# On-chip normalisation and projection of attention output extended from the last unit to three late units

A Trainium2 kernel in Tile, reviewed for correctness before it was run.

## The reference

~~~python
import numpy as np
import jax
import jax.numpy as jnp
def _softmax(x, axis=-1):
    return jax.nn.softmax(x, axis=axis)
def _gelu(x):
    return jax.nn.gelu(x, approximate=True)
def _silu(x):
    return jax.nn.silu(x)
def _sigmoid(x):
    return jax.nn.sigmoid(x)
def _layernorm(x, axis=-1, eps=1e-05):
    m = jnp.mean(x, axis=axis, keepdims=True)
    v = jnp.var(x, axis=axis, keepdims=True)
    return (x - m) / jnp.sqrt(v + eps)
def _scatter_add(tgt, idx, src, axis=0):
    return tgt.at[idx].add(src)
def _segment_sum(src, seg, n):
    return jax.ops.segment_sum(src, seg, n)
kernel_name = 'mk_seq_preln_d1_jaxref_r4_86b858'
def setup_inputs(seed: int=0):
    np.random.seed(seed)
    _w = jnp.asarray
    def _L0_attn_setup():
        import math
        import jax, jax.numpy as jnp
        import numpy as np
        N_EMBD = 256
        N_HEAD = 16
        HEAD_DIM = N_EMBD // N_HEAD
        def alibi_slopes(n_heads):
            start = 2.0 ** (-2.0 ** (-(math.log2(n_heads) - 3)))
            return np.array([start * start ** i for i in range(n_heads)], dtype=np.float32)
        key = jax.random.key(seed)
        k1, k2, k3 = jax.random.split(key, 3)
        B, T, C = (2, 512, N_EMBD)
        x = jax.random.normal(k1, (B, T, C), dtype=jnp.float32)
        w_attn = jax.random.normal(k2, (3 * C, C), dtype=jnp.float32) * (1.0 / math.sqrt(C))
        w_proj = jax.random.normal(k3, (C, C), dtype=jnp.float32) * (1.0 / math.sqrt(C))
        return {'x': x, 'w_attn': w_attn, 'w_proj': w_proj}
    _L0_attn_in = _L0_attn_setup()
    def _L0_ffn_setup():
        import jax, jax.numpy as jnp
        import numpy as np
        H = 16
        E = 8
        EPS = 1e-05
        def _layernorm(x, g, b):
            mu = jnp.mean(x, axis=-1, keepdims=True)
            var = jnp.mean(jnp.square(x - mu), axis=-1, keepdims=True)
            return (x - mu) * jax.lax.rsqrt(var + EPS) * g + b
        key = jax.random.key(seed)
        T, B, C = (256, 8, 256)
        ks = jax.random.split(key, 12)
        s = 0.02
        return {'x': jax.random.normal(ks[0], (T, B, C), jnp.float32), 'in_proj_w': jax.random.normal(ks[1], (3 * C, C), jnp.float32) * s, 'in_proj_b': jnp.zeros((3 * C,), jnp.float32), 'out_w': jax.random.normal(ks[2], (C, C), jnp.float32) * s, 'out_b': jnp.zeros((C,), jnp.float32), 'ln1_g': jnp.ones((C,), jnp.float32), 'ln1_b': jnp.zeros((C,), jnp.float32), 'router_w': jax.random.normal(ks[3], (E, C), jnp.float32) * s, 'router_b': jnp.zeros((E,), jnp.float32), 'w1': jax.random.normal(ks[4], (E, C, C), jnp.float32) * s, 'b1': jnp.zeros((E, C), jnp.float32), 'w2': jax.random.normal(ks[5], (E, C, C), jnp.float32) * s, 'b2': jnp.zeros((E, C), jnp.float32), 'ln2_g': jnp.ones((C,), jnp.float32), 'ln2_b': jnp.zeros((C,), jnp.float32)}
    _L0_ffn_in = _L0_ffn_setup()
    _d = {'L0_attn_x': _L0_attn_in['x'], 'L0_attn_w_attn': _L0_attn_in['w_attn'], 'L0_attn_w_proj': _L0_attn_in['w_proj'], 'L0_ffn_in_proj_w': _L0_ffn_in['in_proj_w'], 'L0_ffn_in_proj_b': _L0_ffn_in['in_proj_b'], 'L0_ffn_out_w': _L0_ffn_in['out_w'], 'L0_ffn_out_b': _L0_ffn_in['out_b'], 'L0_ffn_ln1_g': _L0_ffn_in['ln1_g'], 'L0_ffn_ln1_b': _L0_ffn_in['ln1_b'], 'L0_ffn_router_w': _L0_ffn_in['router_w'], 'L0_ffn_router_b': _L0_ffn_in['router_b'], 'L0_ffn_w1': _L0_ffn_in['w1'], 'L0_ffn_b1': _L0_ffn_in['b1'], 'L0_ffn_w2': _L0_ffn_in['w2'], 'L0_ffn_b2': _L0_ffn_in['b2'], 'L0_ffn_ln2_g': _L0_ffn_in['ln2_g'], 'L0_ffn_ln2_b': _L0_ffn_in['ln2_b']}
    _x0 = _d['L0_attn_x']
    _d['L0_attn_x'] = jax.random.normal(jax.random.fold_in(jax.random.key(seed), 1), (4, 1024, 256), dtype=_x0.dtype)
    del _x0
    return _d
def reference(L0_attn_x, L0_attn_w_attn, L0_attn_w_proj, L0_ffn_in_proj_w, L0_ffn_in_proj_b, L0_ffn_out_w, L0_ffn_out_b, L0_ffn_ln1_g, L0_ffn_ln1_b, L0_ffn_router_w, L0_ffn_router_b, L0_ffn_w1, L0_ffn_b1, L0_ffn_w2, L0_ffn_b2, L0_ffn_ln2_g, L0_ffn_ln2_b):
    def _L0_attn_ref(x, w_attn, w_proj):
        import math
        import jax, jax.numpy as jnp
        import numpy as np
        N_EMBD = 256
        N_HEAD = 16
        HEAD_DIM = N_EMBD // N_HEAD
        def alibi_slopes(n_heads):
            start = 2.0 ** (-2.0 ** (-(math.log2(n_heads) - 3)))
            return np.array([start * start ** i for i in range(n_heads)], dtype=np.float32)
        B, T, C = x.shape
        H, D = (N_HEAD, HEAD_DIM)
        qkv = x @ w_attn.T
        q, k, v = jnp.split(qkv, 3, axis=-1)
        q = q.reshape(B, T, H, D).transpose(0, 2, 1, 3)
        k = k.reshape(B, T, H, D).transpose(0, 2, 1, 3)
        v = v.reshape(B, T, H, D).transpose(0, 2, 1, 3)
        att = jnp.einsum('bhqd,bhkd->bhqk', q, k) * (1.0 / math.sqrt(D))
        pos = jnp.arange(T)
        rel = pos[None, :] - pos[:, None]
        slopes = jnp.asarray(alibi_slopes(H))[:, None, None]
        causal = rel <= 0
        bias = jnp.where(causal, slopes * rel, -jnp.inf)
        att = att + bias[None]
        att = jax.nn.softmax(att, axis=-1)
        y = jnp.einsum('bhqk,bhkd->bhqd', att, v)
        y = y.transpose(0, 2, 1, 3).reshape(B, T, C)
        return y @ w_proj.T
    def _L0_ffn_ref(x, in_proj_w, in_proj_b, out_w, out_b, ln1_g, ln1_b, router_w, router_b, w1, b1, w2, b2, ln2_g, ln2_b):
        import jax, jax.numpy as jnp
        import numpy as np
        H = 16
        E = 8
        EPS = 1e-05
        def _layernorm(x, g, b):
            mu = jnp.mean(x, axis=-1, keepdims=True)
            var = jnp.mean(jnp.square(x - mu), axis=-1, keepdims=True)
            return (x - mu) * jax.lax.rsqrt(var + EPS) * g + b
        T, B, C = x.shape
        D = C // H
        qkv = x @ in_proj_w.T + in_proj_b
        q, k, v = jnp.split(qkv, 3, axis=-1)
        q = q.reshape(T, B, H, D)
        k = k.reshape(T, B, H, D)
        v = v.reshape(T, B, H, D)
        scale = 1.0 / np.sqrt(D).astype(np.float32)
        scores = jnp.einsum('tbhd,sbhd->bhts', q, k) * scale
        attn = jax.nn.softmax(scores, axis=-1)
        ctx = jnp.einsum('bhts,sbhd->tbhd', attn, v).reshape(T, B, C)
        attn_out = ctx @ out_w.T + out_b
        h = _layernorm(x + attn_out, ln1_g, ln1_b)
        flat = h.reshape(-1, C)
        logits = flat @ router_w.T + router_b
        probs = jax.nn.softmax(logits, axis=-1)
        _, top_i = jax.lax.top_k(probs, 2)
        assign = jnp.max(top_i, axis=-1)
        out = jnp.zeros_like(flat)
        for e in range(E):
            he = jax.nn.gelu(flat @ w1[e].T + b1[e], approximate=False)
            oe = he @ w2[e].T + b2[e]
            out = jnp.where((assign == e)[:, None], oe, out)
        moe_out = out.reshape(T, B, C)
        return _layernorm(h + moe_out, ln2_g, ln2_b)
    x = L0_attn_x
    x = x + _L0_attn_ref(_layernorm(x, axis=-1), L0_attn_w_attn, L0_attn_w_proj)
    x = x + _L0_ffn_ref(_layernorm(x, axis=-1), L0_ffn_in_proj_w, L0_ffn_in_proj_b, L0_ffn_out_w, L0_ffn_out_b, L0_ffn_ln1_g, L0_ffn_ln1_b, L0_ffn_router_w, L0_ffn_router_b, L0_ffn_w1, L0_ffn_b1, L0_ffn_w2, L0_ffn_b2, L0_ffn_ln2_g, L0_ffn_ln2_b)
    return x
~~~

## The kernel before

This version passed the check below.

Parts that the change does not touch are left out, as marked.

~~~python
import math
from contextlib import ExitStack
import concourse.bass as bass
import concourse.tile as tile
from concourse import mybir
from concourse._compat import with_exitstack
F32 = mybir.dt.float32
BF16 = mybir.dt.bfloat16
I32 = mybir.dt.int32
AF = mybir.ActivationFunctionType
ALU = mybir.AluOpType
AX = mybir.AxisListType
PSUM = bass.MemoryType.PSUM
P = 128
B, T, C = 4, 1024, 256
H, D, E = 16, 16, 8
S = 32
G = H // 4
NT = T // P
CC = C // P
QC = 512
EPS = 1e-5
W = 256
PC = W // P
NC = T // W
VD = D + 1
VS = (H - 1) * VD + S + 1
FIRST = (0, 1, 2, 3, 4, 5)
N_COLUMNS = NT * B
N_FIRST = -(-(len(FIRST) * B * P - (E - 1) * (P - 1)) // P)
N_TILES = N_COLUMNS + E - 2
NOWHERE = 1 << 20
STEEP = -400.0
MASKED = -1e30
LEAST, MOST = 1e-15, 1e15
X_BUFS = 10
N_PROBS = 7
TURNED = 2
EARLY = 0
N_OWN = 4
N_GIVEN = 18
N_W1 = 3
HELD_BACK = 5
TILE = (("PE", 2.6), ("DVE", 1.7), ("ACT", 1.9), ("POOL", 2.3))
TILE_HALF, LAG, COPIED, FIRST_BY, W1_THERE, LOAD_W2 = 1.3, 0.2, 1.0, 0.1, 22.0, 10.0
KQ_BUFS = 2
D_SLOT = 10.0
SWITCH, COLUMN, EXP_AT_ALL, EXP, READ = 0.2, 1 / 600, 0.17, 1 / 1200, 0.7
AHEAD, EARLY_BY, ROOT, OF_D = 1.0, 0.2, 1.4, 0.35
SUMS_BY, INVERTED_BY, Y_BY, DIVIDED_BY, PROJECTED_BY = 7.0, 14.0, 18.0, 29.0, 31.0
EXP_ZERO = -126 * math.log(2.0)
IDENT, MASK_Q, MASK_K, K_ROWS, SLOPES, Q_ROW, IOTA, EARLIER = (
    0, P, 2 * P, 3 * P, 3 * P + T, 3 * P + T + G, 3 * P + T + G + 1, 3 * P + T + G + 1 + E,
)
N_CONST = EARLIER + E * E
B_IN, B_OUT, G1, B1, G2, B2, RB = 0, 3 * C, 4 * C, 5 * C, 6 * C, 7 * C, 8 * C
N_ROWS = 8 * C + E
@with_exitstack
def general_layer(ctx: ExitStack, tc: tile.TileContext, x, wq, wk, wv, wp, w_in, w_out, w_r,
               w1, b1, w2, b2, rows, consts, pick, out):
    nc = tc.nc
    pool = lambda name, bufs, **k: tc.tile_pool(name=name, bufs=bufs, **k)
    keep = ctx.enter_context(pool("keep", 1))
    small = ctx.enter_context(pool("small", 4))
    con = keep.tile([P, N_CONST], F32, tag="con", name="con")
    xs = [keep.tile([P, NT, C], F32, tag=f"x{b}", name=f"x{b}") for b in range(B)]
# ... lines 67 to 73 left out
    def load(name, src, shape, engine=nc.sync, into=keep):
        t = into.tile(shape, F32, tag=name, name=name)
# ... lines 76 to 91 left out
    bf = keep.tile([P, 3 * P], BF16, tag="bf", name="bf")
# ... lines 93 to 95 left out
    pick_bf = keep.tile([E, E * P], BF16, tag="pick_bf", name="pick_bf")
    nc.vector.tensor_copy(pick_bf, pick_sb)
    eps = keep.tile([P, 1], F32, tag="eps", name="eps")
# ... lines 99 to 101 left out
    def normalised(dst, src, n, name):
        stats = small.tile([P, NT, 6], F32, tag="stats", name=f"stats_{name}")
        mv = small.tile([P, NT, 2], F32, tag="mv", name=f"mv_{name}")
        rstd = small.tile([P, NT], F32, tag="rstd", name=f"rstd_{name}")
# ... lines 106 to 114 left out
    def flipped(dst, src, psum, tag, name, copy):
        for cc in range(CC):
            pt = psum.tile([P, QC], F32, tag=tag, name=f"{name}_{cc}")
# ... lines 118 to 122 left out
    with first as part:
# ... lines 124 to 130 left out
        for n in range(2):
            v = pad.tile([P, NT, H, S], F32, tag=f"v{n}", name=f"v{n}")
# ... lines 133 to 135 left out
            m = pad.tile([P, NT, P], F32, tag=f"low{n}", name=f"low{n}")
# ... lines 137 to 139 left out
        def prepare(b):
            xt = act.tile([P, CC, T], F32, tag="xt", name=f"xt_{b}")
            turned[b] = xt
            for hf in range(2):
                xn = act.tile([P, half, C], F32, tag="xn", name=f"xn_{b}_{hf}")
# ... lines 145 to 153 left out
            for i in range(NT):
                pm = ps_m.tile([P, QC], F32, tag="m", name=f"vp_{b}_{i}")
# ... lines 156 to 166 left out
        def largest(b, g):
            name = f"{b}_{g}"
            xt = turned[b]
            qt = heads.tile([P, T], F32, tag="q", name=f"q_{name}")
            kt = heads.tile([P, T], F32, tag="k", name=f"k_{name}")
            for hf in range(T // QC):
                at = slice(hf * QC, (hf + 1) * QC)
                for w, t in ((wq_sb, qt), (wk_sb, kt)):
                    pm = ps_m.tile([P, QC], F32, tag="m", name=f"qkp_{name}")
# ... lines 176 to 191 left out
            part_low = small.tile([P, 2, NT, 4], F32, tag="part_low", name=f"low_{name}")
            nc.gpsimd.memset(part_low[:, 1, :half], 3e38)
            for i in range(NT):
                for c in range(i // half + 1):
                    own = c == i // half
                    width = (i % half + 1) * P if own else QC
                    for pair in range(2):
                        ps = ps_s.tile([P, 2, QC], F32, tag="s", name=f"sq_{name}")
# ... lines 200 to 220 left out
            for hf in range(2):
                pm = ps_m.tile([P, QC], F32, tag="m", name=f"mp_{name}")
# ... lines 223 to 230 left out
        def attend(b, g, ys):
# ... lines 232 to 234 left out
            for c in range(T // QC):
                n_k = half * (c + 1)
                pv = ps_v.tile([P, QC], F32, tag="v", name=f"pv_{name}")
# ... lines 238 to 245 left out
                for kb in range(n_k):
                    own = kb >= half * c
                    off = (kb - half * c) * P if own else 0
                    for pair in range(2):
                        ps = ps_s.tile([P, 2, QC], F32, tag="s", name=f"sk_{name}")
# ... lines 251 to 260 left out
                        pt = probs.tile([P, 2, QC], F32, tag="p", name=f"p_{name}")
                        nc.scalar.activation(pt[:, :, off:], ps[:, :, off:], AF.Exp)
                        waiting.append((kb, off, pair, pt))
                        if len(waiting) > 2:
                            weigh(*waiting.pop(0))
# ... lines 266 to 268 left out
                yt = act.tile([P, QC], F32, tag="yt", name=f"yt_{name}")
                nc.scalar.copy(yt, pv)
                pm = ps_m.tile([P, 4, 4, S], F32, tag="m", name=f"yp_{name}")
# ... lines 272 to 275 left out
                share = small.tile([P, 4, 4], F32, tag="share", name=f"share_{name}")
# ... lines 277 to 286 left out
        def project(b, ys):
            for c in range(T // QC):
                yc = act.tile([P, CC, QC], F32, tag="yc", name=f"yc_{b}_{c}", bufs=1)
                flipped(yc, ys[c], ps_m, "m", f"ycp_{b}_{c}", nc.vector.tensor_copy)
                for i in range(half):
                    pm = ps_m.tile([P, QC], F32, tag="m", name=f"op_{b}_{c}")
# ... lines 293 to 309 left out
        for b in range(B):
            ys = [
                act.tile([P, half, C], F32, tag="ys", name=f"ys_{b}_{c}", bufs=3)
# ... lines 313 to 320 left out
    with ExitStack() as part:
# ... lines 322 to 327 left out
        w1_sb = wts.tile([P, E, CC, C], F32, tag="w1", name="w1")
        w2_sb = wts.tile([P, E, CC, C], F32, tag="w2", name="w2")
# ... lines 330 to 336 left out
        def front(i):
            st = state[i]
            u = act.tile([P, B, C], F32, tag="u", name=f"u_{i}", bufs=1)
            normalised(lambda t: u[:, t], lambda t: xs[t][:, i], B, f"u_{i}")
            ut = act.tile([P, CC, QC], F32, tag="ut", name=f"ut_{i}")
            flipped(ut, u, ps_t, "t", f"utp_{i}", nc.scalar.copy)
            nc.gpsimd.tensor_tensor(u, u, wide(row(B_OUT)), ALU.add)
            qkv = act.tile([P, B, 3 * C], F32, tag="qkv", name=f"qkv_{i}", bufs=1)
            for t in range(B):
                pq = ps_q.tile([P, 2 * QC], F32, tag="q", name=f"qkvp_{i}_{t}")
# ... lines 347 to 354 left out
            sc = act.tile([P, B, B, H], F32, tag="sc", name=f"sc_{i}")
            for t in range(B):
                pr = act.tile([P, B, C], F32, tag="pr", name=f"pr_{i}_{t}")
# ... lines 358 to 362 left out
            top = small.tile([P, B, H], F32, tag="top", name=f"top_{i}")
# ... lines 364 to 367 left out
            tot = small.tile([P, B, H], F32, tag="tot", name=f"tot_{i}")
# ... lines 369 to 371 left out
            ctx_ = act.tile([P, B, C], F32, tag="ctx", name=f"ctx_{i}", bufs=1)
            for t in range(B):
                pr = act.tile([P, B, C], F32, tag="pr", name=f"pv_{i}_{t}")
# ... lines 375 to 384 left out
            ct = act.tile([P, CC, QC], F32, tag="ut", name=f"ct_{i}")
            flipped(ct, ctx_, ps_t, "t", f"ctp_{i}", nc.scalar.copy)
            for t in range(B):
                pm = ps_t.tile([P, QC], F32, tag="t", name=f"ao_{i}_{t}")
# ... lines 389 to 394 left out
            h = act.tile([P, B, C], F32, tag="h", name=f"h_{i}")
# ... lines 396 to 399 left out
            ht = act.tile([P, CC, QC], F32, tag="ht", name=f"ht_{i}")
            flipped(ht, h, ps_t, "t", f"htp_{i}", nc.scalar.copy)
            pm = ps_t.tile([P, QC], F32, tag="t", name=f"rp_{i}")
# ... lines 403 to 408 left out
            key = small.tile([P, B, E], F32, tag="key", name=f"key_{i}")
            best = small.tile([P, B], F32, tag="best", name=f"best_{i}")
# ... lines 411 to 417 left out
            before = act.tile([P, B, E, E], F32, tag="before", name=f"before_{i}", bufs=1)
            equal = act.tile([P, B, E, E], F32, tag="equal", name=f"equal_{i}", bufs=1)
# ... lines 420 to 428 left out
            rank = small.tile([P, B, E], F32, tag="rank", name=f"rank_{i}")
# ... lines 430 to 434 left out
            hot = small.tile([P, B, E], BF16, tag="hot", name=f"hot_{i}")
            nc.vector.tensor_tensor(hot, iota, each_e(best), ALU.is_equal)
            pm = ps_t.tile([P, QC], F32, tag="t", name=f"hp_{i}")
# ... lines 438 to 441 left out
            hot_t = act.tile([E, QC], F32, tag="hot_t", name=f"hot_t_{i}")
            hot_bf = act.tile([E, QC], BF16, tag="hot_bf", name=f"hot_bf_{i}")
# ... lines 444 to 447 left out
        def experts(i):
# ... lines 449 to 451 left out
            for e in range(E):
                pb = ps_t.tile([P, QC], F32, tag="t", name=f"pick_{i}_{e}")
# ... lines 454 to 456 left out
                he = act.tile([P, CC, QC], F32, tag="he", name=f"he_{i}_{e}", bufs=E)
                for fc in range(CC):
                    ph = ps_h.tile([P, QC], F32, tag="h", name=f"hid_{i}_{e}_{fc}")
# ... lines 460 to 464 left out
                    ge = act.tile([P, QC], F32, tag="ge", name=f"ge_{i}_{e}_{fc}", bufs=3)
                    at = e * CC + fc
                    nc.scalar.activation(ge, ph, AF.Gelu, bias=b1_sb[:, at:at + 1])
                    nc.vector.tensor_tensor(he[:, fc], ge, pb, ALU.mult)
                st["he"].append(he)
                yield
            h = st["h"]
            for t in range(B):
                po = ps_o.tile([P, QC], F32, tag="o", name=f"moe_{i}_{t}")
                for e in range(E):
                    for fc in range(CC):
                        nc.tensor.matmul(
                            po[:, :C], st["he"][e][:, fc, t * P:(t + 1) * P], w2_sb[:, e, fc],
                            start=e == 0 and fc == 0, stop=False,
                        )
                nc.tensor.matmul(
                    po[:, :C], st["hot_t"][:, t * P:(t + 1) * P], b2_sb, start=False, stop=True
                )
                nc.vector.tensor_tensor(h[:, t], h[:, t], po[:, :C], ALU.add)
                yield
            o = act.tile([P, B, C], F32, tag="o", name=f"o_{i}", bufs=1)
# ... lines 486 to 493 left out
            st.clear()
        for _ in front(0):
            pass
        for i in range(NT):
            nxt = front(i + 1) if i + 1 < NT else iter(())
            for n, _ in enumerate(experts(i)):
                if n % 3 == 0:
# ... lines 501 to 522 left out
def fast_layer(ctx: ExitStack, tc: tile.TileContext, odd, x, wq, wk, wv, wp, w_in, w_out, w_r,
# ... lines 524 to 529 left out
    def told(ins, operands):
# ... lines 531 to 533 left out
        for seen, half in mine:
            for other, theirs in seen[1 - half]:
# ... lines 536 to 538 left out
                ):
                    tc.declare_no_dep(ins.ins, other, reason="another bank of the pair")
            seen[half].append((ins.ins, spans))
    nc = Core(tc.nc, told)
    pool = lambda name, bufs, **k: tc.tile_pool(name=name, bufs=bufs, **k)
# ... lines 544 to 546 left out
    xpool = ctx.enter_context(pool("xpool", X_BUFS))
    fact = ctx.enter_context(pool("fact", 1))
    ends = ctx.enter_context(pool("ends", 1))
    ctx.enter_context(tc.manual_schedule())
    attention = ExitStack()
    pad = attention.enter_context(pool("pad", 1))
    act = attention.enter_context(pool("act", 1))
    probs = attention.enter_context(pool("probs", N_PROBS))
    ps_s = attention.enter_context(pool("ps_s", 1, space=PSUM))
    def const(name, shape, dtype=F32, into=keep):
        return into.tile(shape, dtype, tag=name, name=name)
# ... lines 558 to 563 left out
    def pair_of_banks(name):
        half_of.clear()
        n_pairs[0] += 1
        taken.append(n_pairs[0] % 4)
        return ps_s.tile([P, 2, QC], F32, tag=f"s{n_pairs[0] % 4}", name=name)
    def bank(name):
        if tail_banks:
            return tail_banks[0].tile([P, QC], F32, tag="m", name=name)
# ... lines 572 to 574 left out
        halves[pair.tensor.name] = [], []
        half_of.append(pair[:, 1])
        return pair[:, 0]
    batches = [(c, b) for c in range(NC) for b in range(B)]
    units = [(n, 0, PC if n < (NC - 1) * B else 1) for n in range(NC * B)]
    units += [(n, i, 1) for i in range(1, PC) for n in range((NC - 1) * B, NC * B)]
    last_unit = len(units) - 1
    xs = {}
    def load_x(n):
        c, b = batches[n]
        t = xpool.tile([P, PC, C], F32, tag="x", name=f"x_{c}_{b}")
        nc.sync.dma_start(
            t, x[b].rearrange("(n p) c -> p n c", p=P)[:, PC * c:PC * (c + 1)]
        )
        xs[c, b] = t
# ... lines 590 to 593 left out
    slotted = fact.tile([P, 2, CC, G * P], F32, tag="qkv", name="slotted")
# ... lines 595 to 604 left out
    mask = fact.tile([P, P], F32, tag="sc", name="mask")
    nc.scalar.dma_start(mask, consts[:, MASK_Q:MASK_Q + P])
    wp_sb = load("wp", wp, [P, CC, C], into=ends)
    w_in_sb = const("w_in", [P, CC, 3 * C + E])
    nc.sync.dma_start(w_in_sb[:, :, :3 * C], w_in)
# ... lines 610 to 625 left out
    pos = fact.tile([P, T], F32, tag="pr", name="pos", bufs=2)
# ... lines 627 to 631 left out
    nc.gpsimd.tensor_copy(q_pos, pos[:, :W])
    values = [const(f"v{n}", [P, NT, VS], into=pad) for n in range(2)]
    own_e_i = const("own_e_i", [P, 1], I32)
    nc.vector.tensor_single_scalar(own_e_i, number_i, E - 1, op=ALU.bitwise_and)
# ... lines 636 to 641 left out
    nc.vector.tensor_scalar(is_one, number, float(D + 1), None, ALU.is_equal)
    at_block = const("at_block", [P, NT])
    steep = const("steep", [P, NT])
    for i in range(NT):
        nc.vector.tensor_scalar(at_block[:, i:i + 1], number, float(D + 2 + i), None, ALU.is_equal)
    nc.vector.tensor_scalar(steep, at_block, STEEP, None, ALU.mult)
# ... lines 648 to 661 left out
    def query_rows(c, g):
# ... lines 663 to 665 left out
        if g == 0:
            for n in range(PC):
                early = qt[:, n * P:n * P + P // 2]
                i = PC * c + n
                nc.vector.tensor_scalar(early, early, steep[:, i:i + 1], None, ALU.add)
    def norm_tiles(name, tag=""):
        return [
            small.tile([P, B] + shape, F32, tag=kind + tag, name=f"{kind}_{name}")
# ... lines 674 to 692 left out
    def norm_apply(dst, src, n, mv, rstd, name, scalar=False):
        if scalar:
            shift = small.tile([P, B], F32, tag="shift", name=f"shift_{name}")
# ... lines 696 to 707 left out
    k_of = [dram.tile([C, W + T], F32, tag=f"k_{b}", name=f"k_{b}") for b in range(B)]
    v_of = [dram.tile([P, NT, VS], F32, tag=f"v_{b}", name=f"v_{b}") for b in range(B)]
    y_of, r_of = (
        [
            dram.tile(shape + [size * P], F32, tag=f"{name}_{u}", name=f"{name}_{u}")
# ... lines 713 to 723 left out
    def x_norm(n, stage):
# ... lines 725 to 730 left out
        else:
            xn = act.tile([P, PC, C], F32, tag="xn", name=f"xn_{n}")
            norm_apply(lambda i: xn[:, i], src, PC, *held.pop(("norm", n)), f"x_{n}")
            held["xn", n] = xn
    def turn(n):
        xn = held.pop(("xn", n))
        xt = act.tile([P, CC, W], F32, tag="xt", name=f"xt_{n}", bufs=2)
# ... lines 738 to 746 left out
    def project_qk(n, half):
# ... lines 748 to 756 left out
        kq = act.tile([P, 2, W], F32, tag=f"kq{half}", name=f"kq_{n}_{half}", bufs=KQ_BUFS)
# ... lines 758 to 813 left out
    def score(u, g, r):
# ... lines 815 to 831 left out
        for pair in range(2):
            pt = probs.tile([P, 2, QC], F32, tag="p", name=f"p_{name}_{pair}")
# ... lines 834 to 837 left out
        if own:
            for pt in pts:
                blocks = pt.rearrange("p j (n q) -> p j n q", q=W)[:, :, :, 0:P]
                if size == 1:
                    blocks = pt[:, :, width - P:width].unsqueeze(2)
                nc.gpsimd.affine_select(
                    blocks, blocks, pattern=[[0, 2], [0, size], [1, P]],
                    compare_op=ALU.is_ge, fill=0.0, base=0, channel_multiplier=-1,
                )
        return pts
    def weigh(rounds_):
        parts = []
        for u, g, r, pts in rounds_:
            if not parts or parts[-1][0] != (u, g):
                parts.append(((u, g), []))
            parts[-1][1].append((r, pts))
        pm = pair_of_banks("pv_{}_{}_{}".format(*rounds_[0][:3]))[:, 0]
        for k, ((u, g), of_part) in enumerate(parts):
            n, i, size = units[u]
            c, b = batches[n]
            vt = values[b % 2]
            pv = pm[:, k * W:k * W + size * P]
            blocks = [
                (kb, off, pts, first) for r, pts in of_part
                for first, (kb, off) in zip((True, False, False, False), blocks_of(u, r))
            ]
            for m, (kb, off, pts, first) in enumerate(blocks):
                at_p = 0 if first else at_p
                to = at_p + size * P - off
                for h in range(4):
                    at = (4 * g + h) * VD
# ... lines 869 to 874 left out
        for k, ((u, g), of_part) in enumerate(parts):
            n, i, size = units[u]
            c = batches[n][0]
            pv = pm[:, k * W:k * W + size * P]
            if of_part[0][0] == 0 and g % 2 == 0:
                held["yt", g // 2] = ends.tile(
                    [P, 2, W], F32, tag="yt", name=f"yt_{u}_{g}", bufs=2
                )
            yt = held["yt", g // 2][:, :, :size * P]
            if of_part[0][0] == 0:
                nc.scalar.copy(yt[:, g % 2], pv)
# ... lines 886 to 891 left out
    def heads_of(n):
        return y_of[n].rearrange("g p w -> (g p) w").rearrange("(h s) w -> h s w", s=S)
    def load_sums(u):
        part_of_row = units[u][2] * H
        nc.sync.dma_start(
            sums[u], heads_of(u)[:, D].rearrange("h (k w) -> h k w", w=part_of_row)
        )
    def invert(u):
        width = units[u][2] * H
        inverse = small.tile([P, H * W // P], F32, tag="inverse", name=f"inverse_{u}", bufs=2)
# ... lines 902 to 905 left out
    def load_y(u):
        width = units[u][2] * P
        yc, su = (
            ends.tile([P, CC, W], F32, tag=tag, name=f"{tag}_{u}", bufs=2)[:, :, :width]
            for tag in ("yc", "su")
        )
        some = P // D
        for cc in range(CC):
            at = slice(some * cc, some * (cc + 1))
            nc.sync.dma_start(
                su[:, cc], r_of[u][at].unsqueeze(1).to_broadcast([some, D, width])
            )
            nc.sync.dma_start(yc[:, cc], heads_of(u)[at, :D])
        held["y", u] = yc, su
    def divide(u):
        yc, su = held["y", u]
        nc.vector.tensor_tensor(yc, yc, su, ALU.mult)
    def add_attended(u, pm):
        n, i, size = units[u]
        at = xs[batches[n]][:, i:i + size].rearrange("p n c -> p (n c)")
        nc.vector.tensor_tensor(at, at, pm[:, :size * C], ALU.add)
    def project(u):
        yc, _ = held.pop(("y", u))
        pm = bank(f"op_{u}")
        for i in range(units[u][2]):
            for cc in range(CC):
# ... lines 932 to 934 left out
                )
        add_attended(u, pm)
    slot_sum = const("slot_sum", [P, P])
    nc.gpsimd.memset(slot_sum, 0.0)
# ... lines 939 to 941 left out
    def load_slotted():
        held["wp"] = []
        for pair in range(G // 2):
            w = xpool.tile([P, 2, C], F32, tag="x", name=f"wp_slots{pair}")
            nc.gpsimd.memset(w, 0.0)
            for j in range(4):
                nc.sync.dma_start(
                    w[j * S:j * S + D],
                    wp[:, pair].rearrange("(g j d) c -> j d g c", g=2, d=D)[j],
                )
            held["wp"].append(w)
    def normalise(g):
        if g % 2 == 0:
            held["yn", g // 2] = ends.tile([P, 2, W], F32, tag="su", name=f"yn_{g}", bufs=2)
        yt, yn = (held[k, g // 2][:, g % 2, :P] for k in ("yt", "yn"))
        pm = bank(f"sum_{g}")[:, :P]
        nc.tensor.matmul(pm, slot_sum, yt, start=True, stop=True)
        nc.vector.reciprocal(yn, pm)
        nc.vector.tensor_tensor(yn, yn, yt, ALU.mult)
    def project_slots():
        pm = bank(f"op_{last_unit}")
        for g in range(G):
            nc.tensor.matmul(
                pm[:, :C], held["yn", g // 2][:, g % 2, :P], held["wp"][g // 2][:, g % 2],
                start=g == 0, stop=g == G - 1,
            )
        add_attended(last_unit, pm)
    def numbered(name, shape, pattern, up=0, base=0, dtype=F32, into=keep):
        n = const(name + "_i", shape, I32, into)
        nc.gpsimd.iota(n, pattern=pattern, base=base, channel_multiplier=up)
# ... lines 972 to 993 left out
    class Routing:
        def __init__(self):
            self.placed = 0
        def prepare(self):
            self.so_far = const("so_far", [P, E], BF16)
            nc.vector.memset(self.so_far, 0.0)
            self.rows_of = dram.tile([N_COLUMNS * P, 2 * C], F32, tag="rows", name="rows")
# ... lines 1001 to 1003 left out
            self.expert, self.rank = (
                const(name, [P, NT, B]) for name in ("expert", "rank")
            )
            self.by_128, self.left, self.tile_of, self.late = (
# ... lines 1008 to 1011 left out
        def split(self, lo, hi):
            flat = self.rank.rearrange("p k t -> p (k t)")[:, lo:hi]
            whole = keep.tile([P, hi - lo], I32, tag="whole", name=f"whole{lo}")
# ... lines 1015 to 1037 left out
        def count_first(self):
            pm = bank("counts")
            nc.tensor.matmul(pm[:, :E], ones_bf, self.so_far, start=True, stop=True)
            count = keep.tile([P, E], F32, tag="count", name="count")
            nc.vector.tensor_scalar(count, pm[:, :E], float(P - 1), None, ALU.subtract)
            some = len(FIRST) * B
            full = keep.tile([P, E, some], F32, tag="full", name="full")
# ... lines 1045 to 1051 left out
        def count_all(self, hot):
            self.all = bank("counts_all")[:, :E]
            for k, of_one in enumerate([self.so_far] + [hot[:, t] for t in range(B)]):
                nc.tensor.matmul(self.all, ones_bf, of_one, start=k == 0, stop=k == B)
        def looked_up(self, dst, own, of_expert, name):
            n = own.shape[1]
            told = keep.tile([P, N_COLUMNS, E], F32, tag="looked", name=name)[:, :n]
# ... lines 1059 to 1062 left out
        def past(self, lo, hi, until, name):
            n = hi - lo
            past = keep.tile([P, N_TILES, E], F32, tag="past", name="past_" + name)[:, :n]
# ... lines 1066 to 1113 left out
        def tabulate_rest(self):
            lo, hi = N_COLUMNS - B, N_COLUMNS
            whole = keep.tile([P, E], I32, tag="count", name="whole_all")
# ... lines 1117 to 1148 left out
        def tabulate(self, n, first, end, tile_of, whose):
# ... lines 1150 to 1153 left out
            in_tile = keep.tile([P, 3 * most], BF16, tag="in_tile", name=f"in_tile{n}")
# ... lines 1155 to 1238 left out
    def prepare_biases(stage):
        if stage == 0:
            b1_rows = fact.tile([E, C], F32, tag="equal", name="b1_rows")
# ... lines 1242 to 1245 left out
            b2_rows = fact.tile([E, C], F32, tag="before", name="b2_rows")
            nc.scalar.dma_start(b2_rows, b2)
            b_row = fact.tile([1, 2 * C], F32, tag="u", name="b_row", bufs=2)
# ... lines 1249 to 1261 left out
        rest = fact.tile([n, width], F32, tag="pr", name="rest", bufs=2)
        nc.vector.tensor_copy(rest, src)
        pieces = fact.tile([n, 3, width], BF16, tag="turned", name="pieces", bufs=TURNED)
# ... lines 1265 to 1270 left out
    def prepare_router(stage):
        gain, shift, b_out, b_v = (columns[:, k].unsqueeze(2) for k in range(4))
        if stage == 0:
# ... lines 1274 to 1278 left out
            router["turned"] = fact.tile([P, CC, C], F32, tag="ctx", name="turned_w")
# ... lines 1280 to 1287 left out
            flat = router["flat"] = fact.tile(
# ... lines 1289 to 1295 left out
        if stage == 2:
# ... lines 1297 to 1302 left out
            passed = fact.tile([P, C + E], F32, tag="ctx", name="passed")
# ... lines 1304 to 1332 left out
    def front(i, fact, more, last):
# ... lines 1334 to 1341 left out
        u_ = fact.tile([P, B, C + E], F32, tag="u", name=f"u_{i}", bufs=1 + more)
# ... lines 1343 to 1347 left out
        def flipped(src, name):
            dst = fact.tile(
# ... lines 1350 to 1369 left out
        qkv = fact.tile([P, B, 3 * C + E], F32, tag="qkv", name=f"qkv_{i}")
# ... lines 1371 to 1396 left out
        sc = fact.tile([P, B, B, H], F32, tag="sc", name=f"sc_{i}")
        for t in range(B):
# ... lines 1399 to 1401 left out
            pr = fact.tile([P, B, C], F32, tag="pr", name=f"pr_{i}_{t}", bufs=2)
# ... lines 1403 to 1408 left out
        top = small.tile([P, B, H], F32, tag="top", name=f"top_{i}", bufs=1)
# ... lines 1410 to 1417 left out
        tot = small.tile([P, B, H], F32, tag="tot", name=f"tot_{i}", bufs=1)
# ... lines 1419 to 1421 left out
        def weighted(t):
            pr = fact.tile([P, B, C], F32, tag="pr", name=f"pv_{i}_{t}", bufs=2)
# ... lines 1424 to 1430 left out
        if last:
            ct = fact.tile(
# ... lines 1433 to 1452 left out
        else:
            ctx_ = fact.tile([P, B, C], F32, tag="ctx", name=f"ctx_{i}")
# ... lines 1455 to 1481 left out
        taken = small.tile([P, B, E], F32, tag="taken", name=f"taken_{i}", bufs=2)
# ... lines 1483 to 1496 left out
        key = small.tile([P, B, E], F32, tag="key", name=f"key_{i}", bufs=2)
        best = small.tile([P, B], F32, tag="best", name=f"best_{i}", bufs=2)
# ... lines 1499 to 1507 left out
        before = fact.tile([P, B, E, E], F32, tag="before", name=f"before_{i}")
        equal = fact.tile([P, B, E, E], F32, tag="equal", name=f"equal_{i}")
# ... lines 1510 to 1519 left out
        rank = small.tile([P, B, E], F32, tag="rank", name=f"rank_{i}", bufs=2)
# ... lines 1521 to 1526 left out
        hot = small.tile([P, B, E], BF16, tag="hot", name=f"hot_{i}", bufs=2)
# ... lines 1528 to 1552 left out
        here = small.tile([P, E], F32, tag="here", name=f"here_{i}")
# ... lines 1554 to 1562 left out
    class Tile:
# ... lines 1564 to 1589 left out
        def copy_w1(self):
# ... lines 1591 to 1595 left out
            self.w1 = late["work"].tile(
# ... lines 1597 to 1601 left out
        def stages(self):
            work, ps, j, name = late["work"], late["ps"], self.j, self.name
            pt = ps.tile([P, CC, P], F32, tag="t", name=f"mtp_{name}")
            for cc in range(CC):
                nc.tensor.transpose(pt[:, cc], self.hx[:, cc * P:(cc + 1) * P], ident)
            mt = work.tile([P, CC, P], F32, tag="mt", name=f"mt_{name}")
# ... lines 1608 to 1618 left out
            ph = ps.tile([P, CC, P], F32, tag="h", name=f"hid_{name}")
# ... lines 1620 to 1629 left out
            ge = work.tile([P, CC, P], F32, tag="ge", name=f"ge_{name}")
            nc.scalar.activation(ge, ph, AF.Gelu)
            yield
            if late["n_oe"] % 2 == 0:
                if late["wide"] and late["n_oe"] % 4:
                    late["oe"] = bank(f"oe_{name}").rearrange("p (k c) -> p k c", c=C)
                else:
                    late["oe"] = ps.tile([P, 2, C], F32, tag="o", name=f"oe_{name}", bufs=3)
# ... lines 1638 to 1648 left out
    def finish_tiles(two):
# ... lines 1650 to 1661 left out
        for k, t in enumerate(two):
            o = late["work"].tile([P, C], F32, tag="o", name=f"o_{t.name}", bufs=4)
# ... lines 1664 to 1683 left out
    class Experts:
# ... lines 1685 to 1714 left out
        def advance(self, finish=True):
# ... lines 1716 to 1725 left out
            for it in last + self.under_way[::-1]:
                t, stages = it
                if next(stages, self) is self:
                    self.under_way.remove(it)
                    self.done.append(t)
            self.under_way += last
    experts = Experts()
    class Running:
# ... lines 1734 to 1736 left out
        def next(self):
            self.kind = next(self.stages, "end")
            if self.kind != "end":
                self.kind, self.cost, *self.more = self.kind
    queue, running = [], []
    to_load, left_x = [], [0] * NC
    def load_next():
        while to_load and (
            to_load[0] < X_BUFS or left_x[(to_load[0] - X_BUFS) // B] == PC
        ):
            load_x(to_load.pop(0))
# ... lines 1748 to 1765 left out
    def start_fronts():
        while queue and len(running) < 2:
            running.append(Running(queue.pop(0)))
    def take_E(some=True):
        start_fronts()
        left = some
        while left:
            left = False
            for it in list(running):
                now, kind = time["PE"], it.kind
# ... lines 1776 to 1790 left out
    def take_D(cost):
        for it in list(running):
            while it.kind[0] in "Dd":
                if it.kind == "DQ" and ("qkv",) in held:
                    break
                if it.kind != "d" and it.ready > time["PE"] + EARLY_BY:
# ... lines 1797 to 1799 left out
                if it.kind == "DQ":
                    held["qkv",] = True
                cost += it.cost
                end = product(it.cost, it.next)
                it.ready = max(end + READ, time["DVE"])
            if it.kind == "end":
                running.remove(it)
    begins = [0]
    for u in range(len(units)):
        begins.append(begins[-1] + G * n_rounds(u) // 2)
    of_E, of_D = {}, {}
    def at_E(k, what, cost=0.0):
        of_E.setdefault(k, []).append((cost, what))
    def at_D(k, cost, what):
        of_D.setdefault(k, []).append((cost, what))
    def slots_of(n, half):
        return lambda: [fill_slots(n, 2 * half + k) for k in range(2)]
    for u, (n, i, size) in enumerate(units):
        c, b = batches[n]
        q = begins[u - 1] if u else -2
        e = begins[u + 1]
        if u == n:
            if n > 2:
                at_E(2 * begins[n - 3], lambda n=n: to_load.append(n))
            for k in range(3):
                at_E(2 * q - 7 + k, lambda n=n, k=k: x_norm(n, k), (1.0, 0.0, 0.8)[k])
            at_D(q - 2, 0.9, lambda n=n: turn(n))
            at_D(q - (n == 0), 1.7, lambda n=n: project_qk(n, 0))
            at_D(q + (n > 0), 1.7, lambda n=n: project_qk(n, 1))
            at_D(q + 2, 1.7, lambda n=n: value(n))
        if u > 1:
            at_E(2 * q + 1, lambda u=u: load_values(u))
    due_E, due_D = [], []
    def attended(u, at):
        size = units[u][2]
        if u == last_unit:
            return
        for by, what, cost in (
            (SUMS_BY, load_sums, 0.0), (INVERTED_BY, invert, 0.3), (Y_BY, load_y, 0.0),
            (DIVIDED_BY, divide, 0.5),
        ):
            due_E.append((at + by, cost, lambda what=what: what(u)))
        due_D.append((at + PROJECTED_BY, 0.9 * size, lambda: projected(u)))
    def projected(u):
        n, i, size = units[u]
        c, b = batches[n]
        project(u)
        if b == B - 1:
            queue.extend(front(PC * c + i + k, fact, 1, False) for k in range(size))
    def pop_due(due, now):
        some = sorted((it for it in due if it[0] <= now), key=lambda it: it[0])
        for it in some:
            due.remove(it)
        return [(cost, what) for _, cost, what in some]
    at_E(2 * begins[last_unit] + 1, load_slotted)
    for g in range(2):
        at_D(begins[last_unit] + 2 + g, 0.5, lambda g=g: normalise(g))
    def more_rows():
        nc.vector.tensor_scalar(q_by, q_by, -4.0, at_row, ALU.mult, ALU.add)
        for g in range(G):
# ... lines 1860 to 1871 left out
    for k in range(2):
        at_E(-7 + 3 * k, lambda k=k: clear_values(values[k]))
    at_E(-9, compact_weights)
    at_E(-8, more_rows)
    for g in range(G):
        at_E(-8, lambda g=g: key_rows(g, 0, W, nc.vector if g else nc.gpsimd))
        at_E(1 + g, lambda g=g: key_rows(g, W, T, nc.vector if g else nc.gpsimd))
    at_E(-5, lambda: [fill_slots(0, g) for g in range(2)])
    at_E(-3, lambda: [fill_slots(0, g) for g in range(2, G)])
    at_E(4, prepare)
    at_E(6, part.prepare)
    for k, at in enumerate((-6, 12, 13, 14, 23)):
        at_E(at, lambda k=k: prepare_biases(k))
    at_D(9, 1.0, lambda: prepare_router(0))
    at_D(10, 1.5, lambda: prepare_router(1))
    at_D(11, 1.2, lambda: prepare_router(2))
    fetching = [True]
    def E_slot(k, some=True):
        for cost, what in of_E.pop(k, []) + pop_due(due_E, time["PE"]):
            what()
            busy("DVE", cost)
# ... lines 1893 to 1911 left out
    def score_next(k):
        u, g, r = rounds[k]
        taken.clear()
        waiting.append((u, g, r, score(u, g, r)))
        end, n = on_tensor(SWITCH + columns_of(u, r) * COLUMN), columns_of(u, r)
        for pair in list(taken):
            pair_free[pair] = busy("ACT", EXP_AT_ALL + 2 * n * EXP, end)
        if r == n_rounds(u) - 1 and u < last_unit:
            to_fill.append((u + 1, g))
    def weigh_next(some):
        taken.clear()
# ... lines 1923 to 1946 left out
    half_of.clear()
    tail_banks.append(ctx.enter_context(pool("ps_m", 3, space=PSUM)))
    assert not of_E and not of_D, (sorted(of_E), sorted(of_D))
    for _, what in pop_due(due_E + [], 1e9) + pop_due(due_D + [], 1e9):
        what()
    for it in running:
        it.ready = 0.0
    for g in range(2, G):
        normalise(g)
    load_sums(last_unit)
    project_slots()
    tail = ctx.enter_context(pool("tail", 1))
    work = ctx.enter_context(pool("work", 2))
    ps_x = ctx.enter_context(pool("ps_x", 1, space=PSUM))
# ... lines 1961 to 1964 left out
    late.update(
        tail=tail, work=work, ps=ps_x, wide=False, n_oe=0, n_out=0, n_hid=0,
        w1=w1_sb.rearrange("p e c f -> p (e c f)"), w2=w2_sb.rearrange("p e c f -> p (e c f)"),
    )
    for k in range(EARLY, N_GIVEN):
        if k < EARLY + X_BUFS - B - G // 2:
            given.append(xpool.tile([P, 2 * C], F32, tag="x", name=f"given{k}"))
        else:
            given.append(const(f"given{k}", [P, 2 * C], into=tail))
    for _ in range(N_OWN):
        experts.fetch()
    fetching.clear()
    load_layer(w1_sb, w1)
    running += [Running(it) for it in queue]
    queue.clear()
    good = ends.tile([P, B * NT * H], F32, tag="yc", name="good", bufs=2)
    n_good = small.tile([P, 1], F32, tag="n_good", name="n_good")
    n_bad = small.tile([P, 1], BF16, tag="n_bad", name="n_bad")
    def check_sums():
# ... lines 1984 to 1986 left out
        nc.vector.tensor_scalar(
            n_bad, n_good, -1.0, float(B * NT * H), ALU.mult, ALU.add
        )
    of_late = [(LOAD_W2, lambda: load_layer(w2_sb, w2))]
    late["at_place"] = ends.tile([P, 2 * B, P], BF16, tag="su", name="at_places", bufs=2)
    def prepare_rest():
# ... lines 1993 to 1995 left out
        part.prepare_rest(1)
    threads = [Running(front(NT - 1, fact, 1, True))] + running + [Running(prepare_rest())]
    free = {"PE": 8.0, "DVE": 6.0, "ACT": 2.0, "POOL": 6.0}
    threads[0].ready = 9.0
    engine_of = {"E": "DVE", "P": "DVE", "A": "ACT", "N": "ACT", "R": "POOL", "D": "PE", "d": "PE"}
    def begin(it):
        if it.kind == "DQ" and ("qkv",) in held or it.kind[1:] == "C" and part.placed < NT - 1:
            return 1e9
        return max(it.ready, free[engine_of[it.kind[0]]])
    def take(it, at):
        on, kind, end = engine_of[it.kind[0]], it.kind, at + it.cost
        if kind == "DQ":
            held["qkv",] = True
        free[on] = end
        for cost in it.more:
# ... lines 2011 to 2038 left out
    for _ in range(HELD_BACK // 2):
        tile_step(False)
    for _ in part.tabulate_rest():
        pass
# ... lines 2043 to 2047 left out
    while experts.left():
# ... lines 2049 to 2052 left out
        if n == 11:
            pm = bank("n_badp")
            nc.tensor.matmul(pm[:, :1], ones_bf, n_bad, start=True, stop=True)
            nc.vector.tensor_scalar(odd, pm[:, :1], 0.0, None, ALU.not_equal)
@with_exitstack
def tile_layer(ctx: ExitStack, tc: tile.TileContext, *args):
    nc = tc.nc
    flag = ctx.enter_context(tc.tile_pool(name="flag", bufs=1))
    odd = flag.tile([P, 1], I32, tag="odd", name="odd")
# ... lines 2062 to 2088 left out
def kernel(**inputs):
# ... lines 2090 to 2123 left out
    args = [
        nc.dram_tensor(k, v.shape, mybir.dt.from_np(v.dtype), kind="ExternalInput").ap()
        for k, v in arrays.items()
    ]
    args.append(nc.dram_tensor("out_0_dram", (B, T, C), F32, kind="ExternalOutput").ap())
# ... lines 2129 to 2133 left out
~~~

## The change

The last attention unit already avoids the trip through DRAM for its softmax division: a matmul with `slot_sum` spreads the row sums, VectorE divides, and four matmuls with slotted `wp` weights project the result. The change gives units 15 and 18 the same path, so that the front of each of the last two row tiles can begin earlier. `normalise` and `project_slots` take the unit as an argument, the slotted weights are loaded earlier, and the normalised tiles of the two new units borrow the idle `kq0`/`kq1` slots. A counter per row tile replaces the test on the last batch for queueing a front.

~~~diff
--- before.py
+++ after.py
@@ -578,8 +578,9 @@
     batches = [(c, b) for c in range(NC) for b in range(B)]
     units = [(n, 0, PC if n < (NC - 1) * B else 1) for n in range(NC * B)]
     units += [(n, i, 1) for i in range(1, PC) for n in range((NC - 1) * B, NC * B)]
     last_unit = len(units) - 1
+    on_chip = ((NC * B - 1), last_unit - 1, last_unit)
     xs = {}
     def load_x(n):
         c, b = batches[n]
         t = xpool.tile([P, PC, C], F32, tag="x", name=f"x_{c}_{b}")
@@ -949,24 +950,28 @@
                     w[j * S:j * S + D],
                     wp[:, pair].rearrange("(g j d) c -> j d g c", g=2, d=D)[j],
                 )
             held["wp"].append(w)
-    def normalise(g):
+    def normalise(u, g):
         if g % 2 == 0:
-            held["yn", g // 2] = ends.tile([P, 2, W], F32, tag="su", name=f"yn_{g}", bufs=2)
+            held["yn", g // 2] = (
+                ends.tile([P, 2, W], F32, tag="su", name=f"yn_{u}_{g}", bufs=2)
+                if u == last_unit else
+                act.tile([P, 2, W], F32, tag=f"kq{g // 2}", name=f"yn_{u}_{g}", bufs=KQ_BUFS)
+            )
         yt, yn = (held[k, g // 2][:, g % 2, :P] for k in ("yt", "yn"))
-        pm = bank(f"sum_{g}")[:, :P]
+        pm = bank(f"sum_{u}_{g}")[:, :P]
         nc.tensor.matmul(pm, slot_sum, yt, start=True, stop=True)
         nc.vector.reciprocal(yn, pm)
         nc.vector.tensor_tensor(yn, yn, yt, ALU.mult)
-    def project_slots():
-        pm = bank(f"op_{last_unit}")
+    def project_slots(u):
+        pm = bank(f"op_{u}")
         for g in range(G):
             nc.tensor.matmul(
                 pm[:, :C], held["yn", g // 2][:, g % 2, :P], held["wp"][g // 2][:, g % 2],
                 start=g == 0, stop=g == G - 1,
             )
-        add_attended(last_unit, pm)
+        add_attended(u, pm)
     def numbered(name, shape, pattern, up=0, base=0, dtype=F32, into=keep):
         n = const(name + "_i", shape, I32, into)
         nc.gpsimd.iota(n, pattern=pattern, base=base, channel_multiplier=up)
         if dtype is I32:
@@ -1831,30 +1836,38 @@
             at_E(2 * q + 1, lambda u=u: load_values(u))
     due_E, due_D = [], []
     def attended(u, at):
         size = units[u][2]
-        if u == last_unit:
+        if u in on_chip:
+            if u < last_unit:
+                due_E.append((at + SUMS_BY, 0.0, lambda: load_sums(u)))
             return
         for by, what, cost in (
             (SUMS_BY, load_sums, 0.0), (INVERTED_BY, invert, 0.3), (Y_BY, load_y, 0.0),
             (DIVIDED_BY, divide, 0.5),
         ):
             due_E.append((at + by, cost, lambda what=what: what(u)))
         due_D.append((at + PROJECTED_BY, 0.9 * size, lambda: projected(u)))
+    n_projected = [0] * NT
     def projected(u):
         n, i, size = units[u]
-        c, b = batches[n]
-        project(u)
-        if b == B - 1:
-            queue.extend(front(PC * c + i + k, fact, 1, False) for k in range(size))
+        c = batches[n][0]
+        (project_slots if u in on_chip else project)(u)
+        for k in range(PC * c + i, PC * c + i + size):
+            n_projected[k] += 1
+            if n_projected[k] == B:
+                queue.append(front(k, fact, 1, False))
     def pop_due(due, now):
         some = sorted((it for it in due if it[0] <= now), key=lambda it: it[0])
         for it in some:
             due.remove(it)
         return [(cost, what) for _, cost, what in some]
-    at_E(2 * begins[last_unit] + 1, load_slotted)
-    for g in range(2):
-        at_D(begins[last_unit] + 2 + g, 0.5, lambda g=g: normalise(g))
+    at_E(2 * begins[on_chip[0] - 1], load_slotted)
+    for u in on_chip:
+        for g in range(2 if u == last_unit else G):
+            at_D(begins[u] + 2 + g, 0.5, lambda u=u, g=g: normalise(u, g))
+        if u < last_unit:
+            at_D(begins[u] + 3 + G, 1.8, lambda u=u: projected(u))
     def more_rows():
         nc.vector.tensor_scalar(q_by, q_by, -4.0, at_row, ALU.mult, ALU.add)
         for g in range(G):
             query_rows(0, g)
@@ -1951,11 +1964,11 @@
         what()
     for it in running:
         it.ready = 0.0
     for g in range(2, G):
-        normalise(g)
+        normalise(last_unit, g)
     load_sums(last_unit)
-    project_slots()
+    project_slots(last_unit)
     tail = ctx.enter_context(pool("tail", 1))
     work = ctx.enter_context(pool("work", 2))
     ps_x = ctx.enter_context(pool("ps_x", 1, space=PSUM))
     w1_sb, w2_sb = (const(name, [P, E - 1, CC, C], into=tail) for name in ("w1", "w2"))
~~~

## The check

The check is the build for the chip, then a run in the instruction-level simulator with its race detector on. The run must end, and the outputs must be finite and agree with the reference within bounds. The ways it can end:

A. it passes
B. a data race: two accesses to the same memory (SBUF, PSUM or DRAM) that nothing orders, a PSUM bank conflict among them
C. a semaphore race: a wait that different increments can meet, or an increment or clear that is not ordered with a wait and can change what the wait sees
D. deadlock or hang: instructions wait on each other for ever, whether the build finds the cycle, the simulator stops, or the run times out
E. NaN or inf turns up in an output or on the way
F. wrong values: finite, but they differ from the reference by more than the check allows
G. a read of memory that was never written or still holds another tile's data, or an access out of bounds
H. the build refuses the kernel: no space, an operand or instruction that the hardware rules do not allow, or a check of the builder such as low-precision accumulation
I. the chip stops the program with an error

## The review, before the run

**Numbers.** There are 20 units. Units 0–11 have size 2 and units 12–19 have size 1, so `last_unit` is 19 and `on_chip` is (15, 18, 19). A size-1 unit packs four 128-column blocks into a 512-column round. Its 7 or 8 key blocks therefore take 2 rounds, and a unit takes `G * 2 // 2` = 4 D slots. This gives `begins[14]`=56, `begins[15]`=60, `begins[18]`=72, `begins[19]`=76 and an end at 80. The old code agrees: it placed only g=0 and g=1 of the last unit, at slots 78 and 79, and left the rest to the tail.

**Checked and found safe.**
- `xpool`: `load_slotted` now runs at E slot 112. `x_norm(15)` starts at E slot 105, so x_15 is loaded by then and `left_x[1] == PC` holds. Live tiles are x_8 to x_15 plus two weight tiles, exactly 10.
- `kq0`/`kq1`: the last `project_qk` calls are at D slots 56 and 57. The `yn` tiles come at 62/64 and 74/76 with the same shape and dtype. All uses fall before the end of the attention phase.
- `yt`: `normalise(15, g)` runs at 62–65. Unit 16 first replaces `held["yt", 0]` when it is weighed, at slot 64 or later, after g=0 and g=1 have been read. The lag from scoring is the one the last unit already used.
- Front queue: `n_projected` handles units 12 to 15 finishing in any order. Row tile 7 reaches only 3, and its front is still created by hand in `threads`.
- `load_sums` still runs for units 15 and 18, so `check_sums` has all its sums. The closure over `u` is a function parameter, so it binds correctly.
- PSUM: the new work uses `bank`, with the usual `start`/`stop` flags over g.
- `add_attended` indexes `xs[3,3][:, 0:1]` and `xs[3,2][:, 1:2]`, both live.

**Least trusted: `held["yn", g // 2]` between units 18 and 19.** The key does not contain the unit. The schedule is:
- 74–77: `normalise(18, 0..3)`, which sets `held["yn", 0]` and `held["yn", 1]` to the `kq` tiles.
- 78 = `begins[19] + 2 + 0`: `normalise(19, 0)`. Since `g % 2 == 0`, `held["yn", 0]` becomes `yn_19_0` in `ends`, tag `su`. Only its half `[:, 0, :P]` is written.
- 79 = `begins[18] + 3 + G`: `projected(18)`, hence `project_slots(18)`.
- 79, later in the same list: `normalise(19, 1)`, which writes `yn_19_0[:, 1, :P]`.

The callback for unit 18 is registered before the one for unit 19, so it also runs first within slot 79.

`project_slots(18)` therefore reads `held["yn", g // 2][:, g % 2, :P]` from the wrong tile for g=0 and g=1. For g=0 it gets unit 19's normalised heads, which are written but wrong. For g=1 it reads `yn_19_0[:, 1, :P]` before any write to that half. The `su` slot was last filled by an earlier `load_y`, so those bytes still belong to another tile.

Tile's dependency tracking cannot help. The matmul names `yn_19_0`, and the program order puts its read ahead of the write. Only a write-after-read edge to `normalise(19, 1)` results. Groups 2 and 3 still come from `held["yn", 1]`, unit 18's own tile.

Unit 15 escapes because unit 16 is not on chip and nothing rewrites the key before slot 67. The hazard exists only because units 18 and 19 are neighbours, 4 slots apart, while a unit's projection comes 5 slots after its first normalise.

The simulator should refuse the g=1 matmul operand before any output comparison. If it did not, batch 2's last row tile would be wrong.

A 0.06, B 0.03, C 0.01, D 0.05, E 0.03, F 0.13, G 0.66, H 0.03, I 0.00

Forecast: G

## The result

The version read memory that it had not written, or went out of bounds.

~~~text
RuntimeError: Attempt to read data for sbuf tensor yn_19_0_7660 (id: 809) accessed memory that's potentially conflicting with
  - su_16_7061 (line 910, id: 763)
~~~

## The repair

A later version passed the same check. Against the failing version:

~~~diff
--- before.py
+++ after.py
@@ -947,33 +947,33 @@
             nc.gpsimd.memset(w, 0.0)
             for j in range(4):
                 nc.sync.dma_start(
                     w[j * S:j * S + D],
                     wp[:, pair].rearrange("(g j d) c -> j d g c", g=2, d=D)[j],
                 )
             held["wp"].append(w)
     def normalise(u, g):
         if g % 2 == 0:
-            held["yn", g // 2] = (
-                ends.tile([P, 2, W], F32, tag="su", name=f"yn_{u}_{g}", bufs=2)
+            held["yn", u, g // 2] = (
+                ends.tile([P, 2, W], F32, tag="yc" if g else "su", name=f"yn_{u}_{g}", bufs=2)
                 if u == last_unit else
                 act.tile([P, 2, W], F32, tag=f"kq{g // 2}", name=f"yn_{u}_{g}", bufs=KQ_BUFS)
             )
-        yt, yn = (held[k, g // 2][:, g % 2, :P] for k in ("yt", "yn"))
+        yt, yn = (held[k][:, g % 2, :P] for k in (("yt", g // 2), ("yn", u, g // 2)))
         pm = bank(f"sum_{u}_{g}")[:, :P]
         nc.tensor.matmul(pm, slot_sum, yt, start=True, stop=True)
         nc.vector.reciprocal(yn, pm)
         nc.vector.tensor_tensor(yn, yn, yt, ALU.mult)
     def project_slots(u):
         pm = bank(f"op_{u}")
         for g in range(G):
             nc.tensor.matmul(
-                pm[:, :C], held["yn", g // 2][:, g % 2, :P], held["wp"][g // 2][:, g % 2],
+                pm[:, :C], held["yn", u, g // 2][:, g % 2, :P], held["wp"][g // 2][:, g % 2],
                 start=g == 0, stop=g == G - 1,
             )
         add_attended(u, pm)
     def numbered(name, shape, pattern, up=0, base=0, dtype=F32, into=keep):
         n = const(name + "_i", shape, I32, into)
         nc.gpsimd.iota(n, pattern=pattern, base=base, channel_multiplier=up)
         if dtype is I32:
             return n
         t = const(name, shape, dtype, into)
@@ -1860,19 +1860,19 @@
         some = sorted((it for it in due if it[0] <= now), key=lambda it: it[0])
         for it in some:
             due.remove(it)
         return [(cost, what) for _, cost, what in some]
     at_E(2 * begins[on_chip[0] - 1], load_slotted)
     for u in on_chip:
         for g in range(2 if u == last_unit else G):
             at_D(begins[u] + 2 + g, 0.5, lambda u=u, g=g: normalise(u, g))
         if u < last_unit:
-            at_D(begins[u] + 3 + G, 1.8, lambda u=u: projected(u))
+            at_D(begins[u] + 2 + G, 1.8, lambda u=u: projected(u))
     def more_rows():
         nc.vector.tensor_scalar(q_by, q_by, -4.0, at_row, ALU.mult, ALU.add)
         for g in range(G):
             query_rows(0, g)
     def clear_values(v):
         nc.gpsimd.memset(v, 0.0)
         nc.gpsimd.memset(
             v[:, :, 0:H * VD].rearrange("p n (h d) -> p n h d", d=VD)[:, :, :, D:VD], 1.0
         )
~~~

## Which parts matter

Each of these was run through the same check:

- only the part of the repair at lines 1869 to 1869 (from `at_D(begins[u] + 3 + G, 1.8, lambda u=u: projected(u))`) of the failing version: passed the check

## Why

The fault is a dictionary key that lacks the unit, together with a schedule in which one unit's projection comes one slot after the next unit's first `normalise`. `normalise(u, g)` stores its tile under `held["yn", g // 2]`, and `project_slots(u)` reads back `held["yn", g // 2][:, g % 2, :P]`. The key is right only if every projection comes before the first `normalise` of the next unit in `on_chip`.

Units 18 and 19 are neighbours. The schedule has `at_D(begins[u] + 2 + g, ...)` for `normalise` and `at_D(begins[u] + 3 + G, ...)` for the projection, with G = 4. With two rounds per group, `begins[19]` is `begins[18] + 4`. Counted from `begins[18]`:

- +2 to +5: `normalise(18, 0)` to `normalise(18, 3)` fill the two `kq` tiles.
- +6: `normalise(19, 0)` puts `yn_19_0` (pool `ends`, tag `su`) under `held["yn", 0]` and writes only its half 0.
- +7: `projected(18)` is registered before `normalise(19, 1)`, so it comes first. Its matmuls for g=0 and g=1 now take their operand from `yn_19_0`.

For g=0 the operand is written, but it belongs to unit 19. For g=1 the operand is `[:, 1, :P]`, which `normalise(19, 1)` has not yet written. Those bytes still belong to the slot's previous tile. That tile is `su_16`, made in `load_y(16)` as `[P, CC, W]` cut to 128 columns for a size-1 unit, so its two halves of 128 columns include this region. This matches the message: a read of `yn_19_0` conflicts with `su_16`. Groups 2 and 3 still find unit 18's own tile under `held["yn", 1]`.

One run shows a part of the repair that is enough by itself. Changing only the projection's slot, from `begins[u] + 3 + G` to `begins[u] + 2 + G`, passed. The projection then falls at +6, the same slot as `normalise(19, 0)`. The loop `for u in on_chip` appends unit 18's callback first, so the projection reads the key before it is replaced. This is a cure and does not merely silence the check: all four matmuls of unit 18 get unit 18's tiles. It is a narrow cure, because it rests on registration order within one slot and on the gap of 4.

The new key `held["yn", u, g // 2]`, in both functions, removes the aliasing itself. By the code it should suffice even with the projection left at +7, since the `kq` tiles stay in place and nothing replaces them. That combination was not run. The choice `tag="yc" if g else "su"` moves only the last unit's second tile, and the one-line run passed without it.

Some of this is inferred. The message does not name the reading instruction, and `n_rounds` and the D-slot loop are left out. The gap of 4 fits both runs. A gap of 6 would put `normalise(19, 0)` after the projection and give no overwrite. A gap of 2 would leave the one-line change still failing.

## On a chip

By the code, yes: unit 18's projection would add unit 19's heads for group 0 and leftover `su_16` bytes for group 1 into x, through the slotted `wp` weights, so batch 2's last row tile of x would be silently wrong. The second layer's attention runs across the four batches at each position, so that row tile of the output would be wrong for the other batches too. This rests on the code alone; nothing was run on a chip.

## The review in hindsight

The review named the fault, the tile and the symptom. The deciding step was to write out slot numbers for both neighbours: 78 for `normalise(19, 0)`, 79 for `projected(18)`, and 79 again, later in the list, for `normalise(19, 1)`. It also noticed that only half 0 of `yn_19_0` is written by then. That separates a refused read from a purely wrong value, and so G from F.

It also gave the reason unit 15 is safe under the same key: unit 16 is not on chip, so nothing rewrites the key before slot 67.

The order within slot 79 was taken from registration order, while the loop that runs the list is left out. The tool message agrees with that order. No real flaw shows.

## What to carry to other kernels

When a path written for one unit is widened to several, look for every dictionary key or name that lacks the unit, and write out the slot of each store and each load for neighbouring units. Under a shared key, the last load of one unit must come before the next unit's first store under that key. Here a projection one slot too late was enough to fail, and moving it by that one slot passed. Where such a key points to a tile filled in halves, a late reader can get both the wrong unit's data and bytes of the slot's previous tile.
